# A change to a kernel

A Trainium2 kernel in raw Bass for eight cores. Each change is traced through the code before it is run; then its result is given, and at the end why.

## The inputs

From the reference program:

~~~python
kernel_name = 'mk_prb_d1_jaxref_2048_a9c745'
~~~

The reference program's inputs, by name, type and shape, before any split over the cores:

~~~text
L0_attn_x: float32 [2, 8192, 2048]
L0_attn_Wq: float32 [2048, 2048]
L0_attn_bq: float32 [2048]
L0_attn_Wk: float32 [2048, 512]
L0_attn_bk: float32 [512]
L0_attn_Wv: float32 [2048, 512]
L0_attn_bv: float32 [512]
L0_attn_Wo: float32 [2048, 2048]
L0_attn_bo: float32 [2048]
L0_ffn_wq_gate: int32 [5632, 2048]
L0_ffn_s_gate: float32 [5632]
L0_ffn_wq_up: int32 [5632, 2048]
L0_ffn_s_up: float32 [5632]
L0_ffn_wq_down: int32 [2048, 5632]
L0_ffn_s_down: float32 [2048]
~~~

## The kernel

This version passes the check below. Parts that the changes do not touch are left out, as marked.

~~~python
import collections
import contextlib
import math
import numpy as np
import concourse.bass as bass
import concourse.mybir as mybir
from concourse.bass_utils import run_bass_kernel_spmd
F32 = mybir.dt.float32
BF16 = mybir.dt.bfloat16
U8 = mybir.dt.uint8
AF = mybir.ActivationFunctionType
ALU = mybir.AluOpType
AX = mybir.AxisListType
T = 8192
D = 2048
OWN = 2048
NCH = 16
NHT = 44
NSLOT = 5
EXPS = 1.0 / math.sqrt(128.0)
LN_EPS = 1e-5
UNITS = [(s, h) for s in range(4) for h in range(16)]
PAIRS = [(u, p) for u, (s, _) in enumerate(UNITS) for p in range(8 * (s + 1))]
PAIR_NO = {up: i for i, up in enumerate(PAIRS)}
RING = [(s, g, j) for s in range(4) for g in range(4) for j in range(s + 1)]
RING_NO = {c: n for n, c in enumerate(RING)}
JOB_MM = {"T": 8, "K": 16, "V": 16, "KN": 4, "CK": 1, "Q": 16, "QN": 4, "CQ": 1, "AT": 4, "WO": 16}
JOB_COST = {"T": 2.5, "K": 16, "V": 16, "KN": 4, "CK": 1, "Q": 16, "QN": 4, "CQ": 1, "AT": 1.2, "WO": 16}
def job_order():
    jobs = []
    for r in range(NCH):
        big = [("V", r, t4) for t4 in range(4)] + [("K", r, g) for g in range(4)]
        nxt = [("T", 4 * (r + 1) + i // 2, i % 2) for i in range(8)] if r + 1 < NCH else []
        inside = [[] for _ in range(8)]
        if r == 0:
            for i in range(3):
                inside[i] = [(3, ("T", i + 1, 0)), (9, ("T", i + 1, 1))]
            for i in range(4):
                inside[4 + i] = [(4, nxt[2 * i]), (10, nxt[2 * i + 1])]
        else:
            for i, t in enumerate(nxt):
                inside[i].append((7, t))
        if r and r % 4 == 0:
            inside[0].append((13, ("QN", r // 4 - 1, 3)))
            inside[1].append((13, ("CQ", r // 4 - 1, 3)))
        elif r:
            inside[0].append((13, ("KN", r - 1, 0)))
        jobs += list(zip(big, inside))
        if r % 4 == 3:
            s = r // 4
            inside = [[] for _ in range(16)]
            inside[0].append((12, ("KN", r, 0)))
            inside[1].append((8, ("CK", s, 0)))
            for g in range(3):
                inside[4 * g + 4].append((12, ("QN", s, g)))
                inside[4 * g + 5].append((8, ("CQ", s, g)))
            jobs += [(("Q", s, h), inside[h]) for h in range(16)]
    for o in range(16):
        for s in range(3):
            inside = []
            if (o, s) == (0, 0):
                inside = [(12, ("QN", 3, 3))]
            elif (o, s) == (0, 1):
                inside = [(8, ("CQ", 3, 3))]
            jobs.append((("WO", o, s), inside))
    return jobs
# ... lines 67 to 70 left out
    at = [0]
    pending = collections.deque()
    done = set()
    def small(job):
        seq.append(("J", job, 0, JOB_MM[job[0]]))
        done.add(job)
        return JOB_COST[job[0]]
    def step_job(n, i):
        job, inside = bg[0]
# ... lines 80 to 87 left out
        at[0] = m1
# ... lines 89 to 93 left out
    def flush(job, i):
        while job not in done:
            step_job(16, i)
    def left_to(mark):
        total = 0.0
        for n, (job, inside) in enumerate(bg):
            total += (16 - (at[0] if n == 0 else 0)) * cost[job]
            total += sum(JOB_COST[j[0]] for _, j in inside)
            if job == mark:
                return total
        return 0.0
    def blocked(units_done):
        if not bg:
            return True
        job = bg[0][0]
        return job[0] == "Q" and job[1] > 0 and (job[1] - 1) * 16 + job[2] >= units_done
# ... lines 110 to 148 left out
SEQ = schedule()
JOB_NO = {}
JOB_BANK = {}
BANK_JOBS = ([], [])
# ... lines 153 to 171 left out
SEQ_END = {it[1]: x for x, it in enumerate(SEQ) if it[0] == "J" and it[3] == JOB_MM[it[1][0]]}
SEQ_AV = {it[1]: x for x, it in enumerate(SEQ) if it[0] == "AV"}
WO_LIST = [j for j in JOB_NO if j[0] == "WO"]
WO_NO = {j: n for n, j in enumerate(WO_LIST)}
ROPE_LIST = [j for j in sorted(SEQ_END, key=SEQ_END.get) if j[0] in ("K", "Q")]
ROPE_NO = {j: n for n, j in enumerate(ROPE_LIST)}
WOW_NO = {(o, 0): o for o in range(16)}
WOW_NO.update({(o, 1): 16 + o for o in range(16)})
def ring_last_pair(n):
    s, g, j = RING[n]
    return PAIR_NO[(16 * s + 4 * g + 3, 8 * j + 7)]
def ring_trigger():
    at = {}
    for n, (s, g, j) in enumerate(RING):
        x = SEQ_END[("K", 4 * j + 3, 3)]
        if n >= NSLOT:
            x = max(x, SEQ_AV[ring_last_pair(n - NSLOT)])
        at.setdefault(x, []).append(n)
    return at
RING_AT = ring_trigger()
def build_program():
    nc = bass.Bass("TRN2", target_bir_lowering=False)
    x_in = nc.dram_tensor("x_perm", [T, D], F32, kind="ExternalInput").ap()
    x_own = nc.dram_tensor("x_ownT", [16, 128, OWN], F32, kind="ExternalInput").ap()
    wq = nc.dram_tensor("wq_t", [128, 16, 2048], F32, kind="ExternalInput").ap()
    wk = nc.dram_tensor("wk_t", [128, 8192], F32, kind="ExternalInput").ap()
    wv = nc.dram_tensor("wv_t", [128, 8192], F32, kind="ExternalInput").ap()
    wo = nc.dram_tensor("wo_t", [128, 16, 2048], F32, kind="ExternalInput").ap()
    bq_t = nc.dram_tensor("bq_t", [128, 16], F32, kind="ExternalInput").ap()
    bk_t = nc.dram_tensor("bk_t", [128, 4], F32, kind="ExternalInput").ap()
    bv_t = nc.dram_tensor("bv_t", [128, 4], F32, kind="ExternalInput").ap()
    bo_t = nc.dram_tensor("bo_t", [128, 16], F32, kind="ExternalInput").ap()
    wg_d = nc.dram_tensor("wg8", [128, 44, 2048], U8, kind="ExternalInput").ap()
    wu_d = nc.dram_tensor("wu8", [128, 44, 2048], U8, kind="ExternalInput").ap()
    wd_d = nc.dram_tensor("wd8", [128, 16, 44 * 128], U8, kind="ExternalInput").ap()
    sg_t = nc.dram_tensor("sg_t", [128, 44], F32, kind="ExternalInput").ap()
    su_t = nc.dram_tensor("su_t", [128, 44], F32, kind="ExternalInput").ap()
    sd_t = nc.dram_tensor("sd_t", [128, 16], F32, kind="ExternalInput").ap()
    ktab_in = nc.dram_tensor("ktab", [16, 128, 1024], F32, kind="ExternalInput").ap()
    qtab_in = nc.dram_tensor("qtab", [4, 128, 1024], F32, kind="ExternalInput").ap()
    mask_in = nc.dram_tensor("mask", [128, 128], F32, kind="ExternalInput").ap()
    ident_in = nc.dram_tensor("ident", [128, 128], F32, kind="ExternalInput").ap()
    out = nc.dram_tensor("out", [16, 128, OWN], F32, kind="ExternalOutput").ap()
    kt_scr = nc.dram_tensor("kt_scr", [4, 128, T], BF16, kind="Internal").ap()
    v_scr = nc.dram_tensor("v_scr", [128, 64, 4, 129], BF16, kind="Internal").ap()
    xo_scr = nc.dram_tensor("xo_scr", [16, 128, OWN], BF16, kind="Internal").ap()
    ft_scr = nc.dram_tensor("ft_scr", [16, 128, OWN], BF16, kind="Internal").ap()
    acc_scr = nc.dram_tensor("acc_scr", [16, 128, OWN], F32, kind="Internal").ap()
    xo_pv = xo_scr.rearrange("a p c -> p a c")
    ft_pv = ft_scr.rearrange("a p c -> p a c")
    def at(name, off, shape, dt):
        return nc.alloc_sbuf_tensor_at(name, shape, dt, offset=off).ap()
    top = [16896]
    def take(name, shape, dt):
        size = int(np.prod(shape[1:])) * {F32: 4, BF16: 2, U8: 1}[dt]
        ap = at(name, top[0], shape, dt)
        top[0] += (size + 31) & ~31
        return ap
    R1 = top[0]
    wkb = take("wkb", [128, 8192], BF16)
    wvb = take("wvb", [128, 8192], BF16)
    xnT = [take(f"xnT{i}", [128, 16, 512], BF16) for i in range(2)]
    xb = [take(f"xb{i}", [128, D], F32) for i in range(2)]
    ktab = take("ktab_s", [128, 1024], F32)
    kb = [take(f"kb{i}", [128, 512], F32) for i in range(2)]
    R2 = top[0]
# ... lines 238 to 240 left out
    R3 = top[0]
# ... lines 242 to 248 left out
    vst = [take(f"vst{i}", [128, 4, 129], BF16) for i in range(2)]
# ... lines 250 to 252 left out
    qtab = take("qtab_s", [128, 1024], F32)
    R3_END = top[0]
    assert R2 - R1 == 90112 and R3 - R2 == 32768
    QT = R3 + NSLOT * (4096 + 4128)
    bvs = take("bvs", [128, 4], F32)
    bqs = take("bqs", [128, 16], F32)
    bks = take("bks", [128, 4], F32)
    sgs = take("sgs", [128, 44], F32)
    sus = take("sus", [128, 44], F32)
    sds = take("sds", [128, 16], F32)
    bos = take("bos", [128, 16], F32)
    ident_bf = take("ident_bf", [128, 128], BF16)
    id4 = take("id4", [4, 4], F32)
    maskb = take("maskb", [128, 2, 64], BF16)
# ... lines 267 to 273 left out
    mkrun = take("mkrun", [4, 1], F32)
    mq4 = take("mq4", [4, 1], F32)
    dgk = take("dgk", [4, 4], BF16)
    dgq = take("dgq", [4, 4], BF16)
# ... lines 278 to 285 left out
    assert top[0] <= 229376, top[0]
    xe = [at(f"xe{i}", R3 + 8192 * i, [128, D], F32) for i in range(4)]
    ident_f = at("ident_f", R3 + 32768, [128, 128], F32)
    mask_f = at("mask_f", R3 + 33280, [128, 128], F32)
    xbuf = [xb[0], xb[1]] + xe + [xb[j % 2] for j in range(6, 64)]
    feat = [at(f"feat{i}", R1 + 16384 * i, [128, 16, 512], BF16) for i in range(4)]
    ost = [at(f"ost{i}", R1 + 65536 + 2048 * i, [128, 512], F32) for i in range(3)]
# ... lines 293 to 296 left out
    FW = [QT, R3]
    wg8 = [at(f"wg8_{i}", FW[i], [128, 2048], U8) for i in range(2)]
    wu8 = [at(f"wu8_{i}", FW[i] + 2048, [128, 2048], U8) for i in range(2)]
# ... lines 300 to 302 left out
    wd8 = [at(f"wd8_{i}", R3 + 20480 + 5632 * i, [128, 44 * 128], U8) for i in range(2)]
# ... lines 304 to 307 left out
    P = nc.alloc_psum_tensor("P", [128, 4096], F32).ap()
    BK = [P[:, 512 * i: 512 * (i + 1)] for i in range(8)]
    BKH = [b.bitcast(BF16) for b in BK]
    SB = [P[:, 1024 * i: 1024 * (i + 1)].rearrange("p (t c) -> p t c", t=2) for i in range(2)]
    AVQ = P[:, 2048:2048 + 684].rearrange("p (a c) -> p a c", a=4)
    with contextlib.ExitStack() as stack:
        def sem(name):
            return stack.enter_context(nc.semaphore(name))
        s_id = sem("ident_ld")
        s_const = sem("const_ld")
        s_prep = sem("const_ready")
        s_vones = sem("v_ones")
        s_wk_ld = [sem(f"wk_ld{i}") for i in range(4)]
        s_wv_ld = [sem(f"wv_ld{i}") for i in range(4)]
        s_x_ld = [sem(f"x_ld{i}") for i in range(2)]
        s_xe_ld = [sem(f"xe_ld{i}") for i in range(4)]
# ... lines 324 to 372 left out
        def bank_of(job):
            return 6 + JOB_BANK[job][0]
        def job_done(e, job):
            b, k = JOB_BANK[job]
            e.wait_ge(s_bgmm[b], k + 1)
        def roped(e, *job):
            e.wait_ge(s_rope, ROPE_NO[job] + 1)
        def job_evicted(e, *jobs):
            for b in range(2):
                n = max([JOB_BANK[j][1] + 1 for j in jobs if JOB_BANK[j][0] == b], default=0)
                if n:
                    e.wait_ge(s_bgev[b], n)
        def x_loaded(e, j):
            if 2 <= j < 6:
                e.wait_ge(s_xe_ld[j - 2], 16)
            else:
                e.wait_ge(s_x_ld[j % 2], 16 if j < 2 else 16 * ((j - 6) // 2 + 2))
        def kv_stored(e, g, r):
            e.wait_ge(s_kst[g % 2], 16 * (2 * r + g // 2 + 1))
            e.wait_ge(s_vst[0], 32 * (r + 1))
            e.wait_ge(s_vst[1], 32 * (r + 1))
        def on_scalar(job):
            return (job[0] == "V" and job[1] < 4) or (job[0] == "T" and job[1] < 16 and job[2] == 1)
        LAST_JOBS = sorted(JOB_NO, key=JOB_NO.get)[-2:]
        NPAIR = len(PAIRS)
        EARLY = PAIR_NO[(59, 31)]
        def sync_program(e):
            e.dma_start(out=xb[0][:], in_=x_in[0:128, :]).then_inc(s_x_ld[0], 16)
            e.dma_start(out=ident_f[:], in_=ident_in[:, :]).then_inc(s_id, 16)
            for j in range(1, 6):
                e.dma_start(out=xbuf[j][:], in_=x_in[128 * j:128 * (j + 1), :]).then_inc(
                    s_x_ld[1] if j == 1 else s_xe_ld[j - 2], 16)
            e.dma_start(out=mask_f[:], in_=mask_in[:, :]).then_inc(s_const, 16)
            e.dma_start(out=bqs[:], in_=bq_t[:, :]).then_inc(s_const, 16)
            e.dma_start(out=bks[:], in_=bk_t[:, :]).then_inc(s_const, 16)
            e.dma_start(out=id4[:], in_=ident_in[0:4, 0:4]).then_inc(s_const, 16)
            e.dma_start(out=ktab[:], in_=ktab_in[0]).then_inc(s_ktab, 16)
            for j in range(6, 8):
                e.wait_ge(s_xn, j - 5)
                e.dma_start(out=xb[j % 2][:], in_=x_in[128 * j:128 * (j + 1), :]
                            ).then_inc(s_x_ld[j % 2], 16)
            e.dma_start(out=bvs[:], in_=bv_t[:, :]).then_inc(s_const, 16)
            e.dma_start(out=sgs[:], in_=sg_t[:, :]).then_inc(s_const, 16)
            e.dma_start(out=sus[:], in_=su_t[:, :]).then_inc(s_const, 16)
            e.dma_start(out=sds[:], in_=sd_t[:, :]).then_inc(s_const, 16)
            e.dma_start(out=bos[:], in_=bo_t[:, :]).then_inc(s_const, 16)
            e.dma_start(out=qtab[:], in_=qtab_in[0]).then_inc(s_qtab, 16)
            for x, it in enumerate(SEQ):
                if it[0] == "J":
                    job, m0, m1 = it[1:]
                    kind, a, b = job
                    if m1 == JOB_MM["T"] and kind == "T" and b == 0 and 8 <= a + 3 < 64:
                        e.wait_ge(s_xn, a + 2)
                        e.dma_start(out=xb[(a + 1) % 2][:],
                                    in_=x_in[(a + 3) * 128:(a + 4) * 128, :]
                                    ).then_inc(s_x_ld[(a + 1) % 2], 16)
                    if m0 == 0 and kind == "WO":
                        w = WO_NO[job]
# ... lines 431 to 438 left out
                    if m1 == JOB_MM[kind]:
                        if kind == "K":
# ... lines 441 to 444 left out
                            if b == 3 and a + 1 < NCH:
                                e.dma_start(out=ktab[:], in_=ktab_in[a + 1]).then_inc(s_ktab, 16)
                        elif kind == "V":
                            job_evicted(e, job)
# ... lines 449 to 463 left out
                        elif kind == "Q" and b == 15:
                            if a < 3:
                                roped(e, "Q", a, 15)
                                e.dma_start(out=qtab[:], in_=qtab_in[a + 1]).then_inc(s_qtab, 16)
                            else:
                                job_done(e, job)
# ... lines 470 to 488 left out
                if it == ("AV", EARLY):
                    e.wait_ge(s_s, EARLY + 1)
                    e.dma_start(out=wg8[0][:], in_=wg_d[:, 0]).then_inc(s_g_ld[0], 16)
                    e.dma_start(out=wu8[0][:], in_=wu_d[:, 0]).then_inc(s_u_ld[0], 16)
                elif it[0] == "F":
                    e.wait_ge(s_av, NPAIR)
                    e.dma_start(out=wg8[1][:], in_=wg_d[:, 1]).then_inc(s_g_ld[1], 16)
                    e.dma_start(out=wu8[1][:], in_=wu_d[:, 1]).then_inc(s_u_ld[1], 16)
                for n in RING_AT.get(x, ()):
                    s, g, j = RING[n]
                    if n >= NSLOT:
                        e.wait_ge(s_av, ring_last_pair(n - NSLOT) + 1)
                    else:
                        e.wait_ge(s_prep, 2)
                    kv_stored(e, g, 4 * j + 3)
                    e.dma_start(out=kring[n % NSLOT][:],
# ... lines 505 to 509 left out
            for F in range(2):
# ... lines 511 to 514 left out
                for ht in range(NHT):
# ... lines 516 to 518 left out
                    e.wait_ge(s_gc, n - 1)
                    e.dma_start(out=wg8[pp][:], in_=wg_d[:, ht]).then_inc(s_g_ld[pp], 16)
                    e.wait_ge(s_uc, n - 1)
                    e.dma_start(out=wu8[pp][:], in_=wu_d[:, ht]).then_inc(s_u_ld[pp], 16)
                for m in range(16 * F, 16 * F + 16):
                    o = m % 16
                    if m >= 2:
                        e.wait_ge(s_dc, m - 1)
                    e.dma_start(out=wd8[m % 2][:], in_=wd_d[:, o]).then_inc(s_d_ld[m % 2], 16)
                    if m == 6:
                        e.dma_start(out=wg8[0][:], in_=wg_d[:, 0]).then_inc(s_g_ld[0], 16)
                        e.dma_start(out=wu8[0][:], in_=wu_d[:, 0]).then_inc(s_u_ld[0], 16)
                    if m == 0:
                        for i in range(3):
# ... lines 533 to 541 left out
        def gpsimd_program(e):
            for i in range(4):
                e.dma_start(out=wvb[:, 2048 * i:2048 * (i + 1)],
                            in_=wv[:, 2048 * i:2048 * (i + 1)]).then_inc(s_wv_ld[i], 16)
            for i in range(4):
                e.dma_start(out=wkb[:, 2048 * i:2048 * (i + 1)],
                            in_=wk[:, 2048 * i:2048 * (i + 1)]).then_inc(s_wk_ld[i], 16)
            e.dma_start(out=wqb[0][:], in_=wq[:, 0]).then_inc(s_wq_ld[0], 16)
            e.dma_start(out=wqb[1][:], in_=wq[:, 1]).then_inc(s_wq_ld[1], 16)
            for i in range(2):
                e.memset(vst[i][:, :, 128:129], 1.0).then_inc(s_vones, 1)
            masked = 0
            for x, it in enumerate(SEQ):
                if it[0] == "S":
# ... lines 556 to 559 left out
                    if em >= 0:
# ... lines 561 to 563 left out
                        if masked == 0:
                            e.wait_ge(s_prep, 2)
                        masked += 1
                        e.tensor_tensor(out=ptb[i % 4][:, :, 32 * em:32 * em + 64],
                                        in0=ptb[i % 4][:, :, 32 * em:32 * em + 64],
                                        in1=maskb[:, :, :], op=ALU.mult).then_inc(s_m, 1)
                elif it[0] == "J" and it[3] == JOB_MM[it[1][0]]:
                    kind, a, b = it[1]
                    if kind == "V" and b == 3:
# ... lines 573 to 591 left out
                    elif kind == "CQ":
# ... lines 593 to 595 left out
                        e.tensor_scalar(out=ccol[:, 4 * b:4 * b + 4], in0=croot[:], scalar1=-1.0,
                                        scalar2=None, op0=ALU.mult).then_inc(s_cc, 1)
                    elif kind == "WO" and b >= 2:
                        k = WOW_NO[(a, b - 2)]
# ... lines 600 to 612 left out
        def vector_program(e):
            count = [0]
            def mark(ins):
                count[0] += 1
                ins.then_inc(s_seq, 1)
            def settle(e):
                e.wait_ge(s_seq, count[0])
# ... lines 620 to 627 left out
            def ln_stats(j):
                i = j % 2
                x_loaded(e, j)
                for k in range(4):
                    st = e.bn_stats(out=stats[i][:, k, :], in_=xbuf[j][:, 512 * k:512 * (k + 1)])
                mark(st)
                settle(e)
                e.bn_aggr(out=mv[i][:], in_=stats[i].rearrange("p a c -> p (a c)")
                          ).then_inc(s_var, 1)
            def ln_norm(j):
                i = j % 2
                e.wait_ge(s_rstd, j + 1)
                if j >= 2:
                    job_done(e, ("T", j - 2, 1))
                e.tensor_scalar(out=xnb[i][:], in0=xbuf[j][:], scalar1=mv[i][:, 0:1],
                                scalar2=rstd[i][:], op0=ALU.subtract,
                                op1=ALU.mult).then_inc(s_xn, 1)
            def cast_gate_up(n):
                pp = n % 2
                e.wait_ge(s_g_ld[pp], 16 * (n // 2 + 1))
                if n >= 2:
                    e.wait_ge(s_u, 2 * (n - 1))
                e.tensor_scalar(out=wgb[pp][:], in0=wg8[pp][:], scalar1=-128.0, scalar2=None,
                                op0=ALU.add).then_inc(s_gc, 1)
                e.wait_ge(s_u_ld[pp], 16 * (n // 2 + 1))
                e.tensor_scalar(out=wub[pp][:], in0=wu8[pp][:], scalar1=-128.0, scalar2=None,
                                op0=ALU.add).then_inc(s_uc, 1)
            def cast_down(m):
                e.wait_ge(s_d_ld[m % 2], 16 * (m // 2 + 1))
                if m >= 2:
                    e.wait_ge(s_dm, 2 * (m - 1))
                e.tensor_scalar(out=wdb[m % 2][:], in0=wd8[m % 2][:], scalar1=-128.0,
                                scalar2=None, op0=ALU.add).then_inc(s_dc, 1)
            ln_stats(0)
            e.wait_ge(s_id, 16)
            e.tensor_copy(out=ident_bf[:], in_=ident_f[:]).then_inc(s_prep, 1)
            ln_norm(0)
            ln_stats(1)
            rope_left = []
            def rope_end():
                if not rope_left:
                    return
                kind, a, b = job = rope_left.pop()
                src = kb[ROPE_NO[job] % 2]
                tab = ktab if kind == "K" else qtab
                if b == 0:
                    if kind == "K":
                        e.wait_ge(s_ktab, 16 * (a + 1))
                    else:
                        e.wait_ge(s_qtab, 16 * (a + 1))
                job_evicted(e, job)
                e.tensor_tensor(out=rb[0:64, :], in0=src[64:128, :], in1=tab[64:128, 512:1024],
                                op=ALU.mult)
                mark(e.tensor_tensor(out=rb[64:128, :], in0=src[0:64, :], in1=tab[0:64, 512:1024],
                                     op=ALU.mult))
                mark(e.tensor_tensor(out=t1[:], in0=src[:], in1=tab[:, 0:512], op=ALU.mult))
                if kind == "K":
                    n = 4 * a + b
                    if n >= 2:
                        e.wait_ge(s_kst[n % 2], 16 * (n // 2))
                    dest = ktst[n % 2][:]
                else:
                    job_done(e, job)
                    dest = qt[:, b * 512:(b + 1) * 512]
                settle(e)
                e.tensor_tensor(out=dest, in0=t1[:], in1=rb[:], op=ALU.add
                                ).then_inc(s_rope, 1)
                if kind == "K":
                    if a and b == 0:
                        job_done(e, ("QN", a // 4 - 1, 3) if a % 4 == 0 else ("KN", a - 1, 0))
                elif b == 0:
                    job_done(e, ("KN", 4 * a + 3, 0))
                elif b % 4 == 0:
                    job_done(e, ("QN", a, b // 4 - 1))
                roped(e, kind, a, b)
                e.tensor_tensor(out=sqb[b % 4][:], in0=dest, in1=dest, op=ALU.mult
                                ).then_inc(s_ksq if kind == "K" else s_qsq, 1)
            for x, it in enumerate(SEQ):
                if it[0] == "AV":
# ... lines 707 to 749 left out
                elif kind in ("K", "Q"):
                    if kind == "K" and a == 0 and b == 0:
                        e.wait_ge(s_const, 144)
                        e.tensor_copy(out=maskb[:, :, :],
                                      in_=mask_f.rearrange("p (t c) -> p t c", t=2)
                                      ).then_inc(s_prep, 1)
                    rope_end()
                    rope_left.append(job)
# ... lines 758 to 765 left out
                elif kind == "KN":
                    job_done(e, job)
                    e.reduce_max(out=mk4[:], in_=P[0:4, 512 * bank:512 * (bank + 1)],
                                 axis=AX.X).then_inc(free, 1)
                    job_evicted(e, job)
                    mark(e.tensor_tensor(out=mkrun[:], in0=mkrun[:], in1=mk4[:], op=ALU.max))
                    settle(e)
                    e.tensor_scalar(out=dgk[:], in0=id4[:], scalar1=mkrun[:, 0:1], scalar2=None,
# ... lines 774 to 777 left out
                elif kind == "QN":
                    job_done(e, job)
                    e.reduce_max(out=mq4[:], in_=P[0:4, 512 * bank:512 * (bank + 1)],
                                 axis=AX.X).then_inc(free, 1)
                    job_evicted(e, job)
                    e.tensor_scalar(out=dgq[:], in0=id4[:], scalar1=mq4[:, 0:1], scalar2=None,
# ... lines 784 to 793 left out
                elif kind == "AT":
                    if a == 0:
                        e.wait_ge(s_const, 144)
# ... lines 797 to 807 left out
                    e.tensor_scalar(out=dest, in0=BKH[bank][:, 0:512], scalar1=bvs[:, g:g + 1],
                                    scalar2=None, op0=ALU.add).then_inc(free, 1)
                    rope_end()
                elif kind == "WO":
# ... lines 812 to 854 left out
        def scalar_program(e):
            def root(j):
                e.wait_ge(s_var, j + 1)
                e.activation(out=lnv[:], in_=mv[j % 2][:, 1:2], func=AF.Ln, bias=eps_c[:]
                             ).then_inc(s_lnv, 1)
                e.wait_ge(s_lnv, j + 1)
                e.activation(out=rstd[j % 2][:], in_=lnv[:], func=AF.Exp, scale=-0.5
                             ).then_inc(s_rstd, 1)
            root(0)
            for x, it in enumerate(SEQ):
# ... lines 865 to 867 left out
                if it[0] == "J" and it[3] == JOB_MM[it[1][0]] and it[1][0] == "CQ":
                    n = 4 * it[1][1] + it[1][2]
                    job_evicted(e, it[1])
                    e.activation(out=cln[:], in_=csq[n % 2][:], func=AF.Ln).then_inc(s_cln, 1)
                    e.wait_ge(s_cln, n + 1)
                    if n:
# ... lines 874 to 876 left out
                if it[0] == "S":
# ... lines 878 to 886 left out
                    e.activation(out=ptb[i % 4][:, :, c0:512], in_=SB[i % 2][:, :, c0:512],
                                 func=AF.Exp, scale=EXPS, bias=ccol[:, h:h + 1]).then_inc(s_p, 1)
                elif it[0] == "J" and it[3] == JOB_MM[it[1][0]]:
                    kind, a, b = job = it[1]
                    bank = bank_of(job)
                    free = s_bgev[bank - 6]
                    if kind in ("K", "Q"):
                        n = ROPE_NO[job]
                        bias = bks[:, b:b + 1] if kind == "K" else bqs[:, b:b + 1]
                        if n == 0:
                            e.wait_ge(s_const, 144)
# ... lines 898 to 902 left out
                    elif kind == "T" and on_scalar(job):
# ... lines 904 to 908 left out
                        e.activation(out=xnT[r % 2][:, 8 * b:8 * b + 8,
                                                    (a % 4) * 128:(a % 4 + 1) * 128],
                                     in_=BKH[bank].rearrange("p (a c) -> p a c", a=8),
                                     func=AF.Identity).then_inc(free, 1)
                    elif kind == "V" and on_scalar(job):
                        n = 4 * a + b
                        if n == 0:
                            e.wait_ge(s_vones, 2)
                        if n >= 2:
                            e.wait_ge(s_vst[b % 2], 16 * (n // 2))
                        job_done(e, job)
                        e.activation(out=vst[b % 2][:, :, 0:128],
                                     in_=BK[bank].rearrange("p (g c) -> p g c", g=4),
                                     func=AF.Identity).then_inc(free, 1)
            for n in range(2 * NHT):
                ht = n % NHT
                for tc in range(2):
# ... lines 926 to 928 left out
                    e.activation(out=fgo[2 * (n % 2) + tc][:], in_=BK[4 * (n % 2) + tc],
                                 func=AF.Silu, scale=sgs[:, ht:ht + 1]).then_inc(s_gs, 1)
        def tensor_program(e):
            def gate_up(F, ht):
# ... lines 933 to 952 left out
                for tc in range(2):
# ... lines 954 to 958 left out
                    umm.then_inc(s_u, 1)
            e.wait_ge(s_prep, 1)
            masked = 0
            for x, it in enumerate(SEQ):
# ... lines 963 to 1005 left out
                else:
# ... lines 1007 to 1012 left out
                    if m0 == 0:
# ... lines 1014 to 1017 left out
                        elif kind == "KN":
# ... lines 1019 to 1039 left out
                    for m in range(m0, m1):
# ... lines 1041 to 1046 left out
                        elif kind == "K":
                            if a == 0 and m % 4 == 0:
                                e.wait_ge(s_wk_ld[m // 4], 16)
                            mm = e.matmul(out=BK[bank], lhsT=wkb[:, 512 * m + b * 128:512 * m + (b + 1) * 128],
                                          rhs=xnT[a % 2][:, m, :], start=first, stop=last)
                        elif kind == "V":
                            if a == 0 and m % 4 == 0:
                                e.wait_ge(s_wv_ld[m // 4], 16)
# ... lines 1055 to 1109 left out
_ROPE_BASE = 1000000.0
def _rope_tables(positions):
    inv = 1.0 / _ROPE_BASE ** (np.arange(0, 64, dtype=np.float64) * 2.0 / 128.0)
    ang = inv[:, None] * np.asarray(positions, dtype=np.float64)[None, :]
    cos, sin = np.cos(ang), np.sin(ang)
    return np.concatenate([np.concatenate([cos, cos], axis=0),
                           np.concatenate([sin, -sin], axis=0)], axis=1).astype(np.float32)
def host_inmaps(L0_attn_x, L0_attn_Wq, L0_attn_bq, L0_attn_Wk, L0_attn_bk,
# ... lines 1118 to 1122 left out
    wk = np.asarray(L0_attn_Wk, dtype=np.float32)
    wv = np.asarray(L0_attn_Wv, dtype=np.float32)
    wo = np.asarray(L0_attn_Wo, dtype=np.float32)
    bq = np.asarray(L0_attn_bq, dtype=np.float32)
    bk = np.asarray(L0_attn_bk, dtype=np.float32)
    bv = np.asarray(L0_attn_bv, dtype=np.float32)
    bo = np.asarray(L0_attn_bo, dtype=np.float32)
# ... lines 1130 to 1132 left out
    sg = np.asarray(L0_ffn_s_gate, dtype=np.float32)
    su = np.asarray(L0_ffn_s_up, dtype=np.float32)
    sd = np.asarray(L0_ffn_s_down, dtype=np.float32)
    def tiled(w):
        return np.ascontiguousarray(
            w.reshape(16, 128, 16, 128).transpose(1, 2, 0, 3)).reshape(128, 16, 2048)
    wgH = np.ascontiguousarray(
        wg.astype(np.uint8).reshape(44, 128, 16, 128).transpose(3, 0, 2, 1)).reshape(128, 44, 2048)
    wuH = np.ascontiguousarray(
        wu.astype(np.uint8).reshape(44, 128, 16, 128).transpose(3, 0, 2, 1)).reshape(128, 44, 2048)
    wdH = np.ascontiguousarray(
        wd.astype(np.uint8).reshape(16, 128, 44, 128).transpose(3, 0, 2, 1)).reshape(128, 16, 5632)
    wqH, woH = tiled(wq), tiled(wo)
    wkH = np.ascontiguousarray(wk.reshape(16, 128, 512).transpose(1, 0, 2)).reshape(128, 8192)
    wvH = np.ascontiguousarray(wv.reshape(16, 128, 512).transpose(1, 0, 2)).reshape(128, 8192)
    bq_t = np.ascontiguousarray(bq.reshape(16, 128).T)
    bk_t = np.ascontiguousarray(bk.reshape(4, 128).T)
    bv_t = np.ascontiguousarray(bv.reshape(4, 128).T)
    bo_t = np.ascontiguousarray(bo.reshape(16, 128).T)
    sg_t = np.ascontiguousarray(sg.reshape(44, 128).T)
    su_t = np.ascontiguousarray(su.reshape(44, 128).T)
    sd_t = np.ascontiguousarray(sd.reshape(16, 128).T)
    ident = np.eye(128, dtype=np.float32)
    in_maps = []
    for cid in range(8):
# ... lines 1158 to 1161 left out
        ktab = np.stack([_rope_tables(perm[512 * r:512 * (r + 1)]) for r in range(16)])
        qpos = 4 * np.arange(OWN) + c
        qtab = np.stack([_rope_tables(qpos[512 * s:512 * (s + 1)]) for s in range(4)])
        allowed = (local[:, None] <= 4 * np.arange(32)[None, :] + c).astype(np.float32)
        one, zero = np.ones((128, 32), np.float32), np.zeros((128, 32), np.float32)
        mask = np.concatenate([allowed, one, zero, allowed], axis=1)
        in_maps.append(dict(
            x_perm=np.ascontiguousarray(x[b][perm]),
            x_ownT=np.ascontiguousarray(x[b, c::4].T).reshape(16, 128, OWN),
            wq_t=wqH, wk_t=wkH, wv_t=wvH, wo_t=woH, bq_t=bq_t, bk_t=bk_t, bv_t=bv_t, bo_t=bo_t,
            wg8=wgH, wu8=wuH, wd8=wdH, sg_t=sg_t, su_t=su_t, sd_t=sd_t,
            ktab=ktab, qtab=qtab, mask=mask, ident=ident,
        ))
    return in_maps
def kernel(**inputs):
    in_maps = host_inmaps(**inputs)
    nc = build_program()
    res = run_bass_kernel_spmd(nc, in_maps, core_ids=list(range(8)))
    full = np.empty((2, T, D), dtype=np.float32)
    for cid in range(8):
        b, c = cid // 4, cid % 4
        full[b, c::4] = np.asarray(res.results[cid]["out"]).reshape(D, OWN).T
    return full
# ... lines 1185 to 1188 left out
~~~

## The check

Each version is built for the chip and then run in the instruction-level simulator with its race detector on. The run must end, and the outputs must be finite and agree with the reference within bounds. A version can fail by a data race, a semaphore race, a deadlock, NaN or inf, wrong values, a read of memory that it has not written, or a refusal by the build. The simulator fills memory that was never written with NaN and refuses most reads of bytes that still belong to an earlier tile.

## Change 1, to the kernel above

~~~diff
--- before.py
+++ after.py
@@ -29,32 +29,41 @@
 def job_order():
     jobs = []
     for r in range(NCH):
-        big = [("V", r, t4) for t4 in range(4)] + [("K", r, g) for g in range(4)]
         nxt = [("T", 4 * (r + 1) + i // 2, i % 2) for i in range(8)] if r + 1 < NCH else []
-        inside = [[] for _ in range(8)]
+        vs = [(("V", r, i), []) for i in range(4)]
+        ks = [(("K", r, i), []) for i in range(4)]
         if r == 0:
+            big = vs + ks
             for i in range(3):
-                inside[i] = [(3, ("T", i + 1, 0)), (9, ("T", i + 1, 1))]
+                vs[i][1].extend([(3, ("T", i + 1, 0)), (9, ("T", i + 1, 1))])
             for i in range(4):
-                inside[4 + i] = [(4, nxt[2 * i]), (10, nxt[2 * i + 1])]
+                ks[i][1].extend([(4, nxt[2 * i]), (10, nxt[2 * i + 1])])
+        elif r % 4 == 0:
+            s = r // 4 - 1
+            qs = [(("Q", s, h), []) for h in range(16)]
+            big = [x for pair in zip(vs, qs) for x in pair] + qs[4:] + ks
+            for t, (_, inside) in zip(nxt, vs + ks):
+                inside.append((7, t))
+            vs[0][1].append((13, ("KN", r - 1, 0)))
+            qs[1][1].append((8, ("CK", s, 0)))
+            for g in range(3):
+                qs[4 * g + 4][1].append((12, ("QN", s, g)))
+                qs[4 * g + 5][1].append((8, ("CQ", s, g)))
+            ks[0][1].append((13, ("QN", s, 3)))
+            ks[1][1].append((13, ("CQ", s, 3)))
         else:
-            for i, t in enumerate(nxt):
-                inside[i].append((7, t))
-        if r and r % 4 == 0:
-            inside[0].append((13, ("QN", r // 4 - 1, 3)))
-            inside[1].append((13, ("CQ", r // 4 - 1, 3)))
-        elif r:
-            inside[0].append((13, ("KN", r - 1, 0)))
-        jobs += list(zip(big, inside))
-        if r % 4 == 3:
-            s = r // 4
-            inside = [[] for _ in range(16)]
-            inside[0].append((12, ("KN", r, 0)))
-            inside[1].append((8, ("CK", s, 0)))
-            for g in range(3):
-                inside[4 * g + 4].append((12, ("QN", s, g)))
-                inside[4 * g + 5].append((8, ("CQ", s, g)))
-            jobs += [(("Q", s, h), inside[h]) for h in range(16)]
+            big = [x for pair in zip(vs, ks) for x in pair]
+            for t, (_, inside) in zip(nxt, big):
+                inside.append((7, t))
+            ks[0][1].append((13, ("KN", r - 1, 0)))
+        jobs += big
+    qs = [(("Q", 3, h), []) for h in range(16)]
+    qs[0][1].append((12, ("KN", 15, 0)))
+    qs[1][1].append((8, ("CK", 3, 0)))
+    for g in range(3):
+        qs[4 * g + 4][1].append((12, ("QN", 3, g)))
+        qs[4 * g + 5][1].append((8, ("CQ", 3, g)))
+    jobs += qs
     for o in range(16):
         for s in range(3):
             inside = []
@@ -197,20 +206,13 @@
     wk = nc.dram_tensor("wk_t", [128, 8192], F32, kind="ExternalInput").ap()
     wv = nc.dram_tensor("wv_t", [128, 8192], F32, kind="ExternalInput").ap()
     wo = nc.dram_tensor("wo_t", [128, 16, 2048], F32, kind="ExternalInput").ap()
-    bq_t = nc.dram_tensor("bq_t", [128, 16], F32, kind="ExternalInput").ap()
-    bk_t = nc.dram_tensor("bk_t", [128, 4], F32, kind="ExternalInput").ap()
-    bv_t = nc.dram_tensor("bv_t", [128, 4], F32, kind="ExternalInput").ap()
-    bo_t = nc.dram_tensor("bo_t", [128, 16], F32, kind="ExternalInput").ap()
+    cst_in = nc.dram_tensor("cst", [128, 148], F32, kind="ExternalInput").ap()
     wg_d = nc.dram_tensor("wg8", [128, 44, 2048], U8, kind="ExternalInput").ap()
     wu_d = nc.dram_tensor("wu8", [128, 44, 2048], U8, kind="ExternalInput").ap()
     wd_d = nc.dram_tensor("wd8", [128, 16, 44 * 128], U8, kind="ExternalInput").ap()
-    sg_t = nc.dram_tensor("sg_t", [128, 44], F32, kind="ExternalInput").ap()
-    su_t = nc.dram_tensor("su_t", [128, 44], F32, kind="ExternalInput").ap()
-    sd_t = nc.dram_tensor("sd_t", [128, 16], F32, kind="ExternalInput").ap()
     ktab_in = nc.dram_tensor("ktab", [16, 128, 1024], F32, kind="ExternalInput").ap()
     qtab_in = nc.dram_tensor("qtab", [4, 128, 1024], F32, kind="ExternalInput").ap()
-    mask_in = nc.dram_tensor("mask", [128, 128], F32, kind="ExternalInput").ap()
-    ident_in = nc.dram_tensor("ident", [128, 128], F32, kind="ExternalInput").ap()
+    idm_in = nc.dram_tensor("idm", [128, 256], F32, kind="ExternalInput").ap()
     out = nc.dram_tensor("out", [16, 128, OWN], F32, kind="ExternalOutput").ap()
     kt_scr = nc.dram_tensor("kt_scr", [4, 128, T], BF16, kind="Internal").ap()
     v_scr = nc.dram_tensor("v_scr", [128, 64, 4, 129], BF16, kind="Internal").ap()
@@ -254,15 +256,10 @@
     R3_END = top[0]
     assert R2 - R1 == 90112 and R3 - R2 == 32768
     QT = R3 + NSLOT * (4096 + 4128)
-    bvs = take("bvs", [128, 4], F32)
-    bqs = take("bqs", [128, 16], F32)
-    bks = take("bks", [128, 4], F32)
-    sgs = take("sgs", [128, 44], F32)
-    sus = take("sus", [128, 44], F32)
-    sds = take("sds", [128, 16], F32)
-    bos = take("bos", [128, 16], F32)
+    cst = take("cst_s", [128, 148], F32)
+    bqs, bks, bvs, bos = cst[:, 0:16], cst[:, 16:20], cst[:, 20:24], cst[:, 24:40]
+    sgs, sus, sds, id4 = cst[:, 40:84], cst[:, 84:128], cst[:, 128:144], cst[0:4, 144:148]
     ident_bf = take("ident_bf", [128, 128], BF16)
-    id4 = take("id4", [4, 4], F32)
     maskb = take("maskb", [128, 2, 64], BF16)
     onehot = take("onehot", [128, 4, 4], BF16)
     ones4 = take("ones4", [4, 128], BF16)
@@ -285,8 +282,9 @@
     ccol = take("ccol", [128, 16], F32)
     assert top[0] <= 229376, top[0]
     xe = [at(f"xe{i}", R3 + 8192 * i, [128, D], F32) for i in range(4)]
-    ident_f = at("ident_f", R3 + 32768, [128, 128], F32)
-    mask_f = at("mask_f", R3 + 33280, [128, 128], F32)
+    idm_f = at("idm_f", R3 + 32768, [128, 256], F32)
+    WST = [QT, QT + 8192, QT + 16384, R2, R2 + 8192, R2 + 16384, QT, QT + 8192]
+    wst = [at(f"wst{i}", WST[i], [128, 2048], F32) for i in range(8)]
     xbuf = [xb[0], xb[1]] + xe + [xb[j % 2] for j in range(6, 64)]
     feat = [at(f"feat{i}", R1 + 16384 * i, [128, 16, 512], BF16) for i in range(4)]
     ost = [at(f"ost{i}", R1 + 65536 + 2048 * i, [128, 512], F32) for i in range(3)]
@@ -317,8 +315,8 @@
         s_const = sem("const_ld")
         s_prep = sem("const_ready")
         s_vones = sem("v_ones")
-        s_wk_ld = [sem(f"wk_ld{i}") for i in range(4)]
-        s_wv_ld = [sem(f"wv_ld{i}") for i in range(4)]
+        s_wst = [sem(f"wkv_ld{i}") for i in range(6)]
+        s_wkv = sem("wkv_cast")
         s_x_ld = [sem(f"x_ld{i}") for i in range(2)]
         s_xe_ld = [sem(f"xe_ld{i}") for i in range(4)]
         s_ktab = sem("ktab_ld")
@@ -398,24 +396,31 @@
         EARLY = PAIR_NO[(59, 31)]
         def sync_program(e):
             e.dma_start(out=xb[0][:], in_=x_in[0:128, :]).then_inc(s_x_ld[0], 16)
-            e.dma_start(out=ident_f[:], in_=ident_in[:, :]).then_inc(s_id, 16)
-            for j in range(1, 6):
+            e.dma_start(out=idm_f[:], in_=idm_in[:, :]).then_inc(s_id, 16)
+            def load_wkv(i):
+                src = wv if i < 4 else wk
+                e.dma_start(out=wst[i][:], in_=src[:, 2048 * (i % 4):2048 * (i % 4 + 1)]
+                            ).then_inc(s_wst[i % 6], 16)
+            def load_x(j):
                 e.dma_start(out=xbuf[j][:], in_=x_in[128 * j:128 * (j + 1), :]).then_inc(
-                    s_x_ld[1] if j == 1 else s_xe_ld[j - 2], 16)
-            e.dma_start(out=mask_f[:], in_=mask_in[:, :]).then_inc(s_const, 16)
-            e.dma_start(out=bqs[:], in_=bq_t[:, :]).then_inc(s_const, 16)
-            e.dma_start(out=bks[:], in_=bk_t[:, :]).then_inc(s_const, 16)
-            e.dma_start(out=id4[:], in_=ident_in[0:4, 0:4]).then_inc(s_const, 16)
+                    s_xe_ld[j - 2] if 2 <= j < 6 else s_x_ld[j % 2], 16)
+            for i in range(4):
+                load_wkv(i)
+            load_x(1)
+            load_wkv(4)
+            load_x(2)
+            e.dma_start(out=cst[:], in_=cst_in[:, :]).then_inc(s_const, 16)
+            load_wkv(5)
+            load_x(3)
             e.dma_start(out=ktab[:], in_=ktab_in[0]).then_inc(s_ktab, 16)
+            for i in range(6, 8):
+                e.wait_ge(s_wkv, i - 5)
+                load_wkv(i)
+            load_x(4)
+            load_x(5)
             for j in range(6, 8):
                 e.wait_ge(s_xn, j - 5)
-                e.dma_start(out=xb[j % 2][:], in_=x_in[128 * j:128 * (j + 1), :]
-                            ).then_inc(s_x_ld[j % 2], 16)
-            e.dma_start(out=bvs[:], in_=bv_t[:, :]).then_inc(s_const, 16)
-            e.dma_start(out=sgs[:], in_=sg_t[:, :]).then_inc(s_const, 16)
-            e.dma_start(out=sus[:], in_=su_t[:, :]).then_inc(s_const, 16)
-            e.dma_start(out=sds[:], in_=sd_t[:, :]).then_inc(s_const, 16)
-            e.dma_start(out=bos[:], in_=bo_t[:, :]).then_inc(s_const, 16)
+                load_x(j)
             e.dma_start(out=qtab[:], in_=qtab_in[0]).then_inc(s_qtab, 16)
             for x, it in enumerate(SEQ):
                 if it[0] == "J":
@@ -540,12 +545,7 @@
             e.wait_ge(s_out[0], 512)
             e.wait_ge(s_out[1], 512)
         def gpsimd_program(e):
-            for i in range(4):
-                e.dma_start(out=wvb[:, 2048 * i:2048 * (i + 1)],
-                            in_=wv[:, 2048 * i:2048 * (i + 1)]).then_inc(s_wv_ld[i], 16)
-            for i in range(4):
-                e.dma_start(out=wkb[:, 2048 * i:2048 * (i + 1)],
-                            in_=wk[:, 2048 * i:2048 * (i + 1)]).then_inc(s_wk_ld[i], 16)
+            e.wait_ge(s_wkv, 6)
             e.dma_start(out=wqb[0][:], in_=wq[:, 0]).then_inc(s_wq_ld[0], 16)
             e.dma_start(out=wqb[1][:], in_=wq[:, 1]).then_inc(s_wq_ld[1], 16)
             for i in range(2):
@@ -569,7 +569,9 @@
                                         in1=maskb[:, :, :], op=ALU.mult).then_inc(s_m, 1)
                 elif it[0] == "J" and it[3] == JOB_MM[it[1][0]]:
                     kind, a, b = it[1]
-                    if kind == "V" and b == 3:
+                    if kind == "K" and b == 3:
+                        if a == 0:
+                            e.wait_ge(s_wkv, 8)
                         job_evicted(e, *[("T", 4 * a + t, hf) for t in range(4) for hf in range(2)])
                         if a % 4 == 0 and a:
                             job_done(e, ("Q", a // 4 - 1, 15))
@@ -660,7 +662,7 @@
                                 scalar2=None, op0=ALU.add).then_inc(s_dc, 1)
             ln_stats(0)
             e.wait_ge(s_id, 16)
-            e.tensor_copy(out=ident_bf[:], in_=ident_f[:]).then_inc(s_prep, 1)
+            e.tensor_copy(out=ident_bf[:], in_=idm_f[:, 0:128]).then_inc(s_prep, 1)
             ln_norm(0)
             ln_stats(1)
             rope_left = []
@@ -749,9 +751,9 @@
                         ln_stats(j + 2)
                 elif kind in ("K", "Q"):
                     if kind == "K" and a == 0 and b == 0:
-                        e.wait_ge(s_const, 144)
+                        e.wait_ge(s_const, 16)
                         e.tensor_copy(out=maskb[:, :, :],
-                                      in_=mask_f.rearrange("p (t c) -> p t c", t=2)
+                                      in_=idm_f[:, 128:256].rearrange("p (t c) -> p t c", t=2)
                                       ).then_inc(s_prep, 1)
                     rope_end()
                     rope_left.append(job)
@@ -770,7 +772,7 @@
                     job_evicted(e, job)
                     mark(e.tensor_tensor(out=mkrun[:], in0=mkrun[:], in1=mk4[:], op=ALU.max))
                     settle(e)
-                    e.tensor_scalar(out=dgk[:], in0=id4[:], scalar1=mkrun[:, 0:1], scalar2=None,
+                    e.tensor_scalar(out=dgk[:], in0=id4, scalar1=mkrun[:, 0:1], scalar2=None,
                                     op0=ALU.mult).then_inc(s_dgk, 1)
                 elif kind == "CK":
                     job_done(e, job)
@@ -780,7 +782,7 @@
                     e.reduce_max(out=mq4[:], in_=P[0:4, 512 * bank:512 * (bank + 1)],
                                  axis=AX.X).then_inc(free, 1)
                     job_evicted(e, job)
-                    e.tensor_scalar(out=dgq[:], in0=id4[:], scalar1=mq4[:, 0:1], scalar2=None,
+                    e.tensor_scalar(out=dgq[:], in0=id4, scalar1=mq4[:, 0:1], scalar2=None,
                                     op0=ALU.mult).then_inc(s_dgq, 1)
                 elif kind == "CQ":
                     job_done(e, job)
@@ -793,7 +795,7 @@
                                     op1=ALU.max).then_inc(free, 1)
                 elif kind == "AT":
                     if a == 0:
-                        e.wait_ge(s_const, 144)
+                        e.wait_ge(s_const, 16)
                     job_done(e, job)
                     g = a % 16 // 4
                     if a >= 48:
@@ -860,7 +862,13 @@
                 e.wait_ge(s_lnv, j + 1)
                 e.activation(out=rstd[j % 2][:], in_=lnv[:], func=AF.Exp, scale=-0.5
                              ).then_inc(s_rstd, 1)
+            def cast_wkv(i):
+                e.wait_ge(s_wst[i % 6], 16 * (i // 6 + 1))
+                dest = wvb if i < 4 else wkb
+                e.activation(out=dest[:, 2048 * (i % 4):2048 * (i % 4 + 1)], in_=wst[i][:],
+                             func=AF.Identity).then_inc(s_wkv, 1)
             root(0)
+            cast_wkv(0)
             for x, it in enumerate(SEQ):
                 if it[0] == "J" and it[2] == 0 and it[1][0] == "T" and it[1][2] == 0 \
                         and it[1][1] + 1 < 64:
@@ -894,7 +902,7 @@
                         n = ROPE_NO[job]
                         bias = bks[:, b:b + 1] if kind == "K" else bqs[:, b:b + 1]
                         if n == 0:
-                            e.wait_ge(s_const, 144)
+                            e.wait_ge(s_const, 16)
                         if n >= 2:
                             e.wait_ge(s_rope, n - 1)
                         job_done(e, job)
@@ -910,6 +918,9 @@
                                                     (a % 4) * 128:(a % 4 + 1) * 128],
                                      in_=BKH[bank].rearrange("p (a c) -> p a c", a=8),
                                      func=AF.Identity).then_inc(free, 1)
+                        if a == 0:
+                            for i in range(1, 4):
+                                cast_wkv(i)
                     elif kind == "V" and on_scalar(job):
                         n = 4 * a + b
                         if n == 0:
@@ -920,6 +931,8 @@
                         e.activation(out=vst[b % 2][:, :, 0:128],
                                      in_=BK[bank].rearrange("p (g c) -> p g c", g=4),
                                      func=AF.Identity).then_inc(free, 1)
+                        if a == 0:
+                            cast_wkv(4 + b)
             for n in range(2 * NHT):
                 ht = n % NHT
                 for tc in range(2):
@@ -1015,6 +1028,9 @@
                             e.wait_ge(s_xn, a + 1)
                         elif kind == "V":
                             job_evicted(e, ("T", 4 * a + b, 0), ("T", 4 * a + b, 1))
+                        elif kind == "K" and b == 0:
+                            job_evicted(e, *[("T", 4 * a + t, hf)
+                                             for t in range(4) for hf in range(2)])
                         elif kind == "KN":
                             e.wait_ge(s_ksq, 4 * (a + 1))
                         elif kind == "CK":
@@ -1046,12 +1062,12 @@
                                              identity=ident_bf[:])
                         elif kind == "K":
                             if a == 0 and m % 4 == 0:
-                                e.wait_ge(s_wk_ld[m // 4], 16)
+                                e.wait_ge(s_wkv, 5 + m // 4)
                             mm = e.matmul(out=BK[bank], lhsT=wkb[:, 512 * m + b * 128:512 * m + (b + 1) * 128],
                                           rhs=xnT[a % 2][:, m, :], start=first, stop=last)
                         elif kind == "V":
                             if a == 0 and m % 4 == 0:
-                                e.wait_ge(s_wv_ld[m // 4], 16)
+                                e.wait_ge(s_wkv, 1 + m // 4)
                             mm = e.matmul(out=BK[bank], lhsT=xnT[a % 2][:, m, b * 128:(b + 1) * 128],
                                           rhs=wvb[:, 512 * m:512 * (m + 1)], start=first, stop=last)
                         elif kind in ("KN", "QN"):
@@ -1145,14 +1161,11 @@
     wqH, woH = tiled(wq), tiled(wo)
     wkH = np.ascontiguousarray(wk.reshape(16, 128, 512).transpose(1, 0, 2)).reshape(128, 8192)
     wvH = np.ascontiguousarray(wv.reshape(16, 128, 512).transpose(1, 0, 2)).reshape(128, 8192)
-    bq_t = np.ascontiguousarray(bq.reshape(16, 128).T)
-    bk_t = np.ascontiguousarray(bk.reshape(4, 128).T)
-    bv_t = np.ascontiguousarray(bv.reshape(4, 128).T)
-    bo_t = np.ascontiguousarray(bo.reshape(16, 128).T)
-    sg_t = np.ascontiguousarray(sg.reshape(44, 128).T)
-    su_t = np.ascontiguousarray(su.reshape(44, 128).T)
-    sd_t = np.ascontiguousarray(sd.reshape(16, 128).T)
     ident = np.eye(128, dtype=np.float32)
+    cst = np.ascontiguousarray(np.concatenate(
+        [bq.reshape(16, 128).T, bk.reshape(4, 128).T, bv.reshape(4, 128).T, bo.reshape(16, 128).T,
+         sg.reshape(44, 128).T, su.reshape(44, 128).T, sd.reshape(16, 128).T, ident[:, 0:4]],
+        axis=1))
     in_maps = []
     for cid in range(8):
         b, c = cid // 4, cid % 4
@@ -1164,13 +1177,13 @@
         qtab = np.stack([_rope_tables(qpos[512 * s:512 * (s + 1)]) for s in range(4)])
         allowed = (local[:, None] <= 4 * np.arange(32)[None, :] + c).astype(np.float32)
         one, zero = np.ones((128, 32), np.float32), np.zeros((128, 32), np.float32)
-        mask = np.concatenate([allowed, one, zero, allowed], axis=1)
+        mask = np.concatenate([ident, allowed, one, zero, allowed], axis=1)
         in_maps.append(dict(
             x_perm=np.ascontiguousarray(x[b][perm]),
             x_ownT=np.ascontiguousarray(x[b, c::4].T).reshape(16, 128, OWN),
-            wq_t=wqH, wk_t=wkH, wv_t=wvH, wo_t=woH, bq_t=bq_t, bk_t=bk_t, bv_t=bv_t, bo_t=bo_t,
-            wg8=wgH, wu8=wuH, wd8=wdH, sg_t=sg_t, su_t=su_t, sd_t=sd_t,
-            ktab=ktab, qtab=qtab, mask=mask, ident=ident,
+            wq_t=wqH, wk_t=wkH, wv_t=wvH, wo_t=woH, cst=cst,
+            wg8=wgH, wu8=wuH, wd8=wdH,
+            ktab=ktab, qtab=qtab, idm=mask,
         ))
     return in_maps
 def kernel(**inputs):
~~~

### Trace

1. The hunks, in order.
- `job_order`: row 0 stays V then K. Rows 4, 8 and 12 interleave V with Q of group r//4-1 and then run K. Other rows alternate V and K. Q of group 3 comes after row 15. KN, CK, QN and CQ move with them.
- DRAM: seven constants become `cst_in` [128,148]; mask and ident become `idm_in` [128,256].
- SBUF: `cst` with slices; `idm_f` at R3+32768; `wst` of eight 8192-byte stages in QT and R2.
- Semaphores: `s_wk_ld` and `s_wv_ld` go; `s_wst` (six) and `s_wkv` come.
- sync: the stage loads, and a new order for the x loads. `s_const` counts 16.
- gpsimd: the weight loads go, `e.wait_ge(s_wkv, 6)` comes; the own-column block moves from V b==3 to K b==3 with a wait for 8.
- vector: ident and mask slices, `id4` without `[:]`, waits of 16.
- scalar: `cast_wkv(0)` after `root(0)`, casts 1 to 3 after a T eviction, casts 4 to 7 after the V evictions of row 0.
- tensor: `s_wkv` waits, and K b==0 waits for the T evictions.
- host: concatenations and a new input map.

2. Job order. Row 4 is V0,Q0,V1,Q1,V2,Q2,V3,Q3,Q4..Q15,K0..K3. `zip(nxt, vs + ks)` gives eight T jobs eight places. KN(3) sits in V0 at 13, before Q0. CK(0) is in Q1 at 8, after it. QN(s,3) is in K0 at 13 and CQ(s,3) in K1 at 13. Row 5 is V0,K0,V1,K1 and so on, with KN(4) in K0. Row 12 has the same form with s=2, and KN(15) moves into Q(3,0). Does any small job precede what it reads? KN(r-1) needs four K squares of the previous row, all issued earlier; QN(s,3) needs Q15, also earlier. `step_job`, `schedule` and parts of the vector loop are partly left out, so which Vector item runs `rope_end` in time for KN and QN is not settled here.

3. Does the vector rope of K(4,0) still protect `sqb[0]`? It waits on `job_done(("QN", 0, 3))`, and that job sits inside K(4,0), before the rope of K(4,0) can start. For K(5,0) the wait is on KN(4), inside K(5,0). These waits point backwards. The T evictions that K b==0 waits for belong to jobs of the preceding row, so that wait points backwards too.

4. Constants. Widths 16+4+4+16+44+44+16+4 total 148. The slices 0:16, 16:20, 20:24, 24:40, 40:84, 84:128, 128:144, 144:148 match the host order. `id4` is rows 0 to 3 of `ident[:, 0:4]`, on partition 0, with the 4 by 4 identity. One DMA makes `s_const` 16, so all three waits of 16 see the full increment. The mask half of `idm_f` is read by Vector after `e.wait_ge(s_id, 16)` earlier in its own stream, and that DMA brings both halves. Space: the old takes are 32+64+32+192+192+64+64 plus 32 for `id4`, 672 bytes; the new one is 592 rounded to 608. The sum shrinks.

5. Stages. `load_wkv(6)` writes QT again after `s_wkv` >= 1, that is after cast 0 has read `wst[0]`; `load_wkv(7)` after 2. `s_wst[0]` carries loads 0 and 6: cast 0 waits for 16, and load 6 is issued only after cast 0 completed, so the two never fill one count together. Cast 6 waits for 16*(6//6+1)=32. QT is R3+41120, past `idm_f`, which ends at R3+33792, and past `xe`, which ends at R3+32768. Most of what else lies at QT and R2 is in left-out lines; the gpsimd waits for 6 and 8 are placed before `wqb` and the own-column work. Each ACTIVATE reads fp32 SBUF and writes bf16 SBUF, legal for ScalarE.

6. Who raises `s_wkv`, and when? Only `cast_wkv` does in the printed code, on ScalarE. The order there:
- `root(0)`, `cast_wkv(0)`: `s_wkv` = 1.
- T(0,0,1), `on_scalar` true, `a == 0`: evict, then casts 1, 2, 3. Now `s_wkv` = 4.
- V(0,0), `on_scalar` true since job[1]=0 < 4: n = 0, waits, activation into `vst[0]`, then `cast_wkv(4)` for 5.
- V(0,1): `cast_wkv(5)` for 6. V(0,2) and V(0,3): 7 and 8.
T(1..3,0,1) have a of 1 to 3 and add no casts. So `s_wkv` reaches 6 only after the branches of V(0,0) and V(0,1) are through.

7. Is V(0,0) on Tensor fed? Its waits are `1 + m // 4`: 1 at m=0, 2 at m=4, 3 at m=8, 4 at m=12. With `s_wkv` at 4 all four are met, so `job_done` can come. K waits for 5 to 8, later.

8. What does ScalarE need in V(0,0) before its cast? `if n == 0: e.wait_ge(s_vones, 2)`, which stands ahead of the activation and of `cast_wkv(4)`. `s_vones` is raised by `e.memset(vst[i][:, :, 128:129], 1.0).then_inc(s_vones, 1)` on gpsimd, twice. In the new gpsimd program the first line is `e.wait_ge(s_wkv, 6)`, then the two `wqb` DMAs, then these memsets. In the old program nothing before the memsets waited; the eight weight DMAs were merely issued. The question is whether the memset can pass the wait. It cannot: the wait sits on the gpsimd queue in front of it, and the Trainium skill describes that queue as strict FIFO.

9. Numbers at the stop: ScalarE holds at V(0,0) with `s_vones` = 0 against 2. gpsimd holds with `s_wkv` = 4 against 6. The missing two increments are casts 4 and 5, behind ScalarE's wait. The missing two `s_vones` are behind gpsimd's wait. Could another place break the ring? The lines left out of `scalar_program` between the prints, and of `gpsimd_program` after the memsets, do not stand between the quoted lines; the diff shows `def gpsimd_program(e):` directly followed by the wait. No other printed increment of either semaphore exists.

10. Does the rest stop too? Tensor runs on to the first job whose PSUM bank awaits V(0,0)'s eviction, then halts. K(0,0) would need `s_wkv` 5 anyway. sync's loads 6 and 7 pass (waits of 1 and 2), but its store of V(0,0) needs `job_evicted`. Nothing completes.

11. Remaining places. The own-column block at K b==3 waits for `job_done(("Q", a // 4 - 1, 15))`, and Q15 precedes K in rows 4, 8, 12, so that direction is sound. Its inner lines are left out, as are some lines of `host_inmaps` before the tables. The printed map supplies `cst` and `idm` with shapes 148 and 256 wide.

12. Weighing. The circular wait of steps 6 to 9 depends on no timing: every schedule reaches it in row 0, before any K, Q or attention job. No race or unwritten read was found on the short stretch before it, though the layout of R2 and QT is hidden. The forecast is a deadlock between ScalarE at the first V eviction and gpsimd at its opening wait.

Verdict before the run: it deadlocks (chance of passing: 3 in 100).

### Result

The version deadlocked.

~~~text
DeadlockException: Deadlock detected!
simulate(): machine quiescent with 5 timeline(s) still parked — deadlock:
  Core 0: PL waits for ACT, ACT waits for PL.
  Core 0: PL is stuck at I-1738 (EventSemaphore, just before kernel.py:549): wkv_cast (Sem110) is 4 and must be >= 6. ACT I-8016 (Activation, kernel.py:868) would add 1, but comes 4 instructions after I-8012, where ACT is stuck; 3 more instructions would add to it.
  Core 0: ACT is stuck at I-8012 (EventSemaphore, just before kernel.py:931): v_ones (Sem103) is 0 and must be >= 2. PL I-1741 (Memset, kernel.py:552) would add 1, but comes 3 instructions after I-1738, where PL is stuck; 1 more instruction would add to it.
  Core 0: PE is stuck at I-13249 (EventSemaphore, just before kernel.py:1060): bg_free1 (Sem134) is 1 and must be >= 2. ACT I-8014 (Activation, kernel.py:931) would add 1, but comes 2 instructions after I-8012, where ACT is stuck; 249 more instructions would add to it.
  Core 0: SP is stuck at I-187 (EventSemaphore, just before kernel.py:454): bg_free1 (Sem134) is 1 and must be >= 2. ACT I-8014 (Activation, kernel.py:931) would add 1, but comes 2 instructions after I-8012, where ACT is stuck; 249 more instructions would add to it.
  Core 0: DVE is stuck at I-3493 (EventSemaphore, just before kernel.py:743): bg_mm1 (Sem132) is 2 and must be >= 3. PE I-13258 (Matmult, kernel.py:1060) would add 1, but comes 9 instructions after I-13249, where PE is stuck; 248 more instructions would add to it.
~~~

## Trying a fix

Steps 8 and 9 found this ring: PL at I-1738 has `wkv_cast` 4 of 6, ACT at I-8012 has `v_ones` 0 of 2. PE, SP and DVE follow. The memsets must precede the wait for 6; waiting for 3 covers `wst[2]`, whose neighbours are unprinted.

~~~diff
--- before.py
+++ after.py
@@ -546,9 +546,10 @@
             e.wait_ge(s_out[1], 512)
         def gpsimd_program(e):
+            e.wait_ge(s_wkv, 3)
+            for i in range(2):
+                e.memset(vst[i][:, :, 128:129], 1.0).then_inc(s_vones, 1)
             e.wait_ge(s_wkv, 6)
             e.dma_start(out=wqb[0][:], in_=wq[:, 0]).then_inc(s_wq_ld[0], 16)
             e.dma_start(out=wqb[1][:], in_=wq[:, 1]).then_inc(s_wq_ld[1], 16)
-            for i in range(2):
-                e.memset(vst[i][:, :, 128:129], 1.0).then_inc(s_vones, 1)
             masked = 0
             for x, it in enumerate(SEQ):
~~~

The failed run reached `s_wkv` 4 without gpsimd, so the wait for 3 passes and both memsets raise `s_vones` to 2. ScalarE then evicts V(0,0) and V(0,1), casts 4 and 5 follow, and the wait for 6 passes before `wqb` overwrites a stage. No space or count changes. The remaining risk is a second fault in the new job order or the hidden layout of QT and R2; the printed waits all point backwards. Chance of passing: 84 in 100.

The patched version passed the check.

The pass confirms that memsets ahead of `e.wait_ge(s_wkv, 6)` open the ring (patched version not run on a chip). The added wait for 3 rests on a guess at `vst`'s unprinted place and holds both memsets until cast 2; no run shows a need for it. "before `wqb` overwrites a stage" is also a guess. "must precede" is too strong: casts 4 and 5 ahead of `e.wait_ge(s_vones, 2)` would open the ring too.

## Why change 1 failed

The deciding rule, that an engine's later instruction does not pass its earlier wait, is shown by the message; the Trainium skill's strict FIFO for ScalarE and GpSimd queues agrees. In the earlier kernel nothing waited before the memsets; the weight loads ahead of them were only issued, and V waited on `s_wv_ld`. A chip would hang as well (not run).

The trace in hindsight. The forecast of the trace was right, by the true cause. Steps 6 to 9 decided it. Step 2 is false at "KN(15) moves into Q(3,0)": the old code already put `("KN", r, 0)` at 12 in the first Q after row 15. Step 3 is false at "belong to jobs of the preceding row": for row 0, T of tiles 1 to 3 sit inside `vs[0]` to `vs[2]` of that same row, still before K. The doubts on hidden `schedule` lines and on the R2 and QT layout rested on left-out lines; the pass of the patched version, which keeps both, shows no failure there in the simulator.

To carry over. When a queue gains a wait on a count that another engine raises, list every increment issued behind that wait and check that the raising engine needs none of them, directly or through a third engine, before reaching the count.
